# A change to a kernel

A Trainium2 kernel in raw Bass. Each change is traced through the code before it is run; then its result is given, and at the end why.

## The inputs

From the reference program:

~~~python
kernel_name = 'mk_xattn_seq_d2_seqx_r4_8b08bb'
~~~

The reference program's inputs, by name, type and shape:

~~~text
x: float32 [8, 112, 512]
ctx_2048: float32 [8, 375, 512]
mask_BxS2_bf1: bool [8, 375]
L0_xattn_ln1_w: float32 [512]
L0_xattn_ln1_b: float32 [512]
L0_xattn_q_w: float32 [512, 512]
L0_xattn_q_b: float32 [512]
L0_xattn_k_w: float32 [512, 512]
L0_xattn_k_b: float32 [512]
L0_xattn_v_w: float32 [512, 512]
L0_xattn_v_b: float32 [512]
L0_xattn_cproj_w: float32 [512, 512]
L0_xattn_cproj_b: float32 [512]
L0_xattn_ln2_w: float32 [512]
L0_xattn_ln2_b: float32 [512]
L0_xattn_fc_w: float32 [512, 2048]
L0_xattn_fc_b: float32 [2048]
L0_xattn_proj_w: float32 [2048, 512]
L0_xattn_proj_b: float32 [512]
L1_xattn_ln1_scale: float32 [512]
L1_xattn_ln1_offset: float32 [512]
L1_xattn_wq1: float32 [512, 2048]
L1_xattn_bq1: float32 [2048]
L1_xattn_wk1: float32 [512, 2048]
L1_xattn_bk1: float32 [2048]
L1_xattn_wv1: float32 [512, 2048]
L1_xattn_bv1: float32 [2048]
L1_xattn_wo1: float32 [2048, 512]
L1_xattn_bo1: float32 [512]
L1_xattn_bias_k1: float32 [1, 1, 16, 128]
L1_xattn_bias_v1: float32 [1, 1, 16, 128]
L1_xattn_ln2_scale: float32 [512]
L1_xattn_ln2_offset: float32 [512]
L1_xattn_wq2: float32 [512, 2048]
L1_xattn_bq2: float32 [2048]
L1_xattn_wk2: float32 [512, 2048]
L1_xattn_bk2: float32 [2048]
L1_xattn_wv2: float32 [512, 2048]
L1_xattn_bv2: float32 [2048]
L1_xattn_wo2: float32 [2048, 512]
L1_xattn_bo2: float32 [512]
L1_xattn_bias_k2: float32 [1, 1, 16, 128]
L1_xattn_bias_v2: float32 [1, 1, 16, 128]
L1_xattn_ln_mlp_scale: float32 [512]
L1_xattn_ln_mlp_offset: float32 [512]
L1_xattn_w_fc1: float32 [512, 2048]
L1_xattn_b_fc1: float32 [2048]
L1_xattn_w_fc2: float32 [2048, 512]
L1_xattn_b_fc2: float32 [512]
~~~

## The kernel

This version passes the check below. Parts that the changes do not touch are left out, as marked.

~~~python
from contextlib import ExitStack
import concourse.bass as bass
from concourse import mybir
F32 = mybir.dt.float32
F32R = mybir.dt.float32r
U8 = mybir.dt.uint8
ACT = mybir.ActivationFunctionType
ALU = mybir.AluOpType
AX_X = mybir.AxisListType.X
ds = bass.ds
P = 128
NB = 8
LQ = 112
LK = 375
KW = LK + 1
D = 512
DT = D // P
ROWS = NB * LQ
RT = ROWS // P
HALF = ROWS // 2
KEY_TILES = [(0, 128), (128, 128), (256, LK - 256)]
GROUPS = 4
PAIRS = NB // 2
NT = 4
# ... lines 25 to 30 left out
A_L1, B_L1, PER_LAYER = 7, 5, 8
A_M1, B_M1 = A_L1 + 2 * PER_LAYER, B_L1 + 2 * PER_LAYER
N_A, N_B = A_M1 + 4, B_M1 + 4
# ... lines 34 to 40 stand in the diff
    def __init__(self, layer, sub, tile0, unit0, batch0):
# ... lines 42 to 48 stand in the diff
        return self.unit0 + self.sub * (tile - self.tile0)
    def vals(self):
        return [n if i < 2 else n + self.layer for i, (_, n) in enumerate(KEY_TILES)]
class Place:
    def __init__(self, att, a, group, pair, parity, final=False):
        self.att, self.a, self.group, self.pair, self.parity = att, a, group, pair, parity
        self.b = 2 * pair + parity
        self.swap = isinstance(self.b, int) and self.b == NB - 1
        self.final_pair = final
        self.final = final and self.swap
        blocks = a * GROUPS + group
        self.batch = att.batch0 + blocks * NB + self.b
        self.same_parity = att.batch0 // 2 + blocks * PAIRS + pair
# ... lines 62 to 67 stand in the diff
        if self.swap:
            return Place(self.att, self.a, self.group + 1, 0, 0)
        if self.parity:
            return Place(self.att, self.a, self.group, self.pair + 1, 0, self.final_pair)
        return Place(self.att, self.a, self.group, self.pair, 1, self.final_pair)
    def key(self, t):
        if t < NT:
            return self, t
        return None if self.final else (self.next(), t - NT)
# ... lines 77 to 84 left out
    def column(self, kind, t):
        if self.att.layer == 0:
            return kind[0] + t
        return N_CB1 * self.a + kind[1] + NT * self.group + t
ATT0 = Attention(0, SUB0, 0, 0, 0)
ATT1 = Attention(1, 1, NB * NT, NB * NT * SUB0, NB)
def wait(eng, sem, value):
    if isinstance(value, int) and value <= 0:
        return
# ... lines 94 to 100 stand in the diff
            return ctx.enter_context(nc.sbuf_tensor(name, shape, dt))
        def sem(name):
            return ctx.enter_context(nc.semaphore(name))
        ctx_t = sb("ctx_t", [P, DT, NB * KW])
# ... lines 105 to 108 left out
        xk = [sb(f"xk_{s}", [P, 32], F32R) for s in ("hi", "lo")]
        bias_row = sb("bias_row", [P, D])
        mask_u8 = sb("mask_u8", [LQ, NB * LK], U8)
        key_cap = sb("key_cap", [LQ, LK])
        act_t = [sb(f"act_t_{s}", [P, DT, ROWS], F32R) for s in ("hi", "lo")]
        w_raw = [sb(f"w_raw_{s}", [P, DT, D]) for s in "ab"]
        w = [[sb(f"w_{s}_{h}", [P, DT, D], F32R) for h in ("hi", "lo")] for s in "ab"]
        cs = [[sb(f"cs{i}_{h}", [P, DT * CHUNK_MAX], F32R) for h in ("hi", "lo")] for i in range(2)]
        q = [[sb(f"q{i}_{h}", [P, NT * LQ], F32R) for h in ("hi", "lo")] for i in range(2)]
        v = [sb(f"v{i}", [P, 3, D]) for i in range(2)]
# ... lines 119 to 126 stand in the diff
        std = sb("std", [P, RT])
        rstd = sb("rstd", [P, RT])
# ... lines 129 to 135 left out
        ps_t = [bank(f"ps_t{i}") for i in range(2)]
        ps_o = [bank(f"ps_o{i}") for i in range(2)]
        ps_y = [ps_k, ps_v]
        start_in, ctx_in_sem, vecs_in = sem("start_in"), sem("ctx_in"), sem("vecs_in")
        vec_t, vec_ev, vec_split, xv_diff, xv_out = (sem(n) for n in ("vec_t", "vec_ev", "vec_split", "xv_diff", "xv_out"))
# ... lines 141 to 143 left out
        w_lo = [sem(f"w_lo_{s}") for s in "ab"]
        ln_stat, ln_agg, ln_eps, ln_std, ln_rstd, ln_xhat, ln_turn, ln_act, ln_hi, ln_lo = (
            sem("ln_" + n) for n in ("stat", "agg", "eps", "std", "rstd", "xhat", "turn", "act", "hi", "lo"))
        bias_in, bias_add = sem("bias_in"), sem("bias_add")
        q_mm, q_act, q_hi, q_lo = (sem("q_" + n) for n in ("mm", "act", "hi", "lo"))
        q_out = [sem(f"q_out{i}") for i in range(2)]
        q_in = [sem(f"q_in{i}") for i in range(2)]
        cs_hi, cs_lo = sem("cs_hi"), sem("cs_lo")
        k_mm, k_hi, k_lo, k_extra = sem("k_mm"), sem("k_hi"), sem("k_lo"), sem("k_extra")
        v_mm, v_ev = sem("v_mm"), sem("v_ev")
        xv_in = [sem(f"xv_in{i}") for i in range(2)]
        s_mm, s_cap, s_max, s_exp, s_rcp, s_norm = (
# ... lines 156 to 189 stand in the diff
            mlp(1, 2, 4, 15 * RT)
            mlp(1, 3, 4, 16 * RT)
        def batches(eng, att, a, prologue, one_batch):
            def pair(group, p, final=False):
# ... lines 194 to 202 left out
            with eng.Fori(0, GROUPS - 1) as group:
                with eng.Fori(0, PAIRS - 1) as p:
                    pair(group, p)
                pair(group, PAIRS - 1)
# ... lines 207 to 215 stand in the diff
            return col_b if att.layer else col_a
        @block.sync
        def _(sp):
            def load_block(slot, n):
                if not exists(slot, n):
                    return
                wait(sp, w_lo[slot], 4 * n)
                src = (blocks_a, blocks_b)[slot][ds(n, 1)].rearrange("o p f -> (o p) f")
                sp.dma_start(w_raw[slot][:].rearrange("p k n -> p (k n)"), src).then_inc(w_in[slot], 16)
            def ln(e, x0):
                wait(sp, bias_add, RT * e)
                sp.dma_start(bias_row[:], row_bias[ds(e, 1), :].partition_broadcast(P)).then_inc(bias_in, 16)
            def query(layer, a, group, slot, n, step):
                for i in range(2 * NT):
# ... lines 230 to 236 stand in the diff
            def load_q(place):
                wait(sp, s_mm, place.att.units_before(place.tile - NT))
                for s in range(2):
                    src = q_scr[s][ds(place.group, 1), ds(place.b, 1)].rearrange("g b p f -> (g b p) f")
                    sp.dma_start(q[place.parity][s][:].bitcast(F32), src).then_inc(q_in[place.parity], 16)
# ... lines 242 to 245 left out
            def attend(att, a):
# ... lines 247 to 253 left out
                def one_batch(place):
                    after = None if place.final else place.next()
                    if after:
                        load_q(after)
                    if place.swap:
# ... lines 259 to 289 stand in the diff
                if isinstance(fg, int) and m == 1 and fg == 3:
                    for r in range(RT):
                        sp.wait_ge(x_add, x0 + r + 1)
                        sp.dma_start(out[r * P:(r + 1) * P, :], x[:, r, :]).then_inc(stored, 16)
                    sp.wait_ge(stored, 16 * RT)
            sp.dma_start(x[:], x_in.rearrange("(r p) d -> p r d", p=P)).then_inc(start_in, 16)
            sp.dma_start(ident[:], eye).then_inc(vecs_in, 16)
            sp.dma_start(prob[0][0:N_CA, 0:P], vec_a).then_inc(vecs_in, 16)
            sp.dma_start(prob[0][:, P:2 * P], vec_b).then_inc(vecs_in, 16)
            sp.dma_start(prob[0][0:32, 2 * P:3 * P], value_rows).then_inc(vecs_in, 16)
            sp.dma_start(prob[0][0:32, 3 * P:4 * P], value_bias_rows).then_inc(vecs_in, 16)
            sp.dma_start(mask_u8[:], mask_in.partition_broadcast(LQ)).then_inc(vecs_in, 16)
# ... lines 302 to 312 stand in the diff
                pool.wait_ge(bias_in, 16 * e + 16)
# ... lines 314 to 336 stand in the diff
                def one_batch(place):
                    for t in range(NT):
                        tile = place.key(t + att.key_ahead)
                        if att.layer == 1 and tile:
# ... lines 341 to 350 stand in the diff
                if not exists(slot, n):
                    return
                act.wait_ge(w_in[slot], 16 * n + 16)
                for s in subs:
                    if free:
                        act.wait_ge(*free(s))
                    act.activation(w[slot][0][:, :, s * P:(s + 1) * P], w_raw[slot][:, :, s * P:(s + 1) * P],
                                   ACT.Identity).then_inc(w_hi[slot], 1)
            def ln(e, x0):
                act.wait_ge(ln_eps, e + 1)
# ... lines 361 to 373 stand in the diff
                    t, half = i // 2, i % 2
                    col = (N_CB1 * a + C_BQ1 if layer else C_BQ0) + NT * group + t
                    act.wait_ge(q_mm, 8 * step + i + 1)
                    wait(act, q_lo, 8 * step + i - 1)
                    act.sem_inc(act_waited, 1)
# ... lines 379 to 381 left out
            def attend(att, a):
# ... lines 383 to 391 left out
                def value(place, i):
                    n = KEY_TILES[i][1]
                    act.wait_ge(v_mm, 3 * place.batch + i + 1)
                    wait(act, av_mm, att.units_before(place.tile - NT))
                    act.activation(v[place.parity][0:n, i, :], ps_v[0:n, :], ACT.Identity).then_inc(v_ev, 1)
# ... lines 397 to 401 left out
                def exp(place, t, j):
                    unit, buf = place.unit + sub * t + j, (j if layer == 0 else t) % 2
                    act.wait_ge(s_max, unit + 1)
                    wait(act, t_mm, unit - 1)
                    src = ps_s[buf] if layer else prob[buf]
# ... lines 407 to 425 stand in the diff
                    exp(*place.at(0, 0, 1))
                    turned(place, 0, 0)
                def one_batch(place):
                    for t in range(NT):
                        for j in range(sub):
# ... lines 431 to 433 left out
                                exp(*place.at(t, j, 2))
                            if place.swap and j == sub - 1:
# ... lines 436 to 450 stand in the diff
                        u = 12 * (4 * m + fg) + 4 * c + f
                        col = (C_FC0, C_FC1)[m] + 4 * fg + f
                        act.wait_ge(h_mm, u + 1)
                        wait(act, h_lo, u - 1)
                        act.sem_inc(act_waited, 1)
                        act.activation(prob[f % 2][:, 0:nr], ps_s[f % 2][:, 0:nr],
                                       ACT.Gelu if m else ACT.Gelu_apprx_tanh,
# ... lines 458 to 467 stand in the diff
                if not exists(slot, n):
                    return
                for s in subs:
                    dve.wait_ge(w_hi[slot], 4 * n + s + 1)
# ... lines 472 to 484 stand in the diff
                    dve.bn_aggr(mean_var[:, r, :], stats[:, r, :]).then_inc(ln_agg, 1)
# ... lines 486 to 490 left out
                def normalized(r):
                    wait(dve, ln_turn, RT * e + r - 1)
# ... lines 493 to 511 stand in the diff
                    dve.wait_ge(q_hi, 8 * step + i + 1)
                    dve.tensor_tensor(lo, prob[half][:, 0:HALF], hi, ALU.subtract).then_inc(q_lo, 1)
                split_lo(slot, n + 1, range(4))
            def attend(att, a):
                sub, layer = att.sub, att.layer
                def context_hi(place):
                    wait(dve, k_mm, place.tile - NT)
                    dve.tensor_copy(cs[place.parity][0][:, 0:DT * KW].rearrange("p (k n) -> p k n", k=DT),
                                    ctx_t[:, :, ds(place.b * KW, KW)]).then_inc(cs_hi, 1)
# ... lines 521 to 546 left out
                def normalize(place, t, j):
                    unit, buf = place.unit + sub * t + j, (j if layer == 0 else t) % 2
                    dve.wait_ge(s_exp, unit + 1)
                    dve.reciprocal(prob_rcp[0:LQ, buf:buf + 1], prob_sum[0:LQ, buf:buf + 1]).then_inc(s_rcp, 1)
# ... lines 551 to 569 stand in the diff
                    if layer == 0:
# ... lines 571 to 578 left out
                def one_batch(place):
                    for t in range(NT):
                        for j in range(sub):
# ... lines 582 to 589 left out
                            if j == att.key_slot and place.key(t + att.key_ahead):
                                key_lo(*place.key(t + att.key_ahead))
                            if (t, j) == att.context_slot and place.after(2):
# ... lines 593 to 610 stand in the diff
                    wait(dve, y_mm, x0 + MLP_CHUNKS[0][1] // P if c == 2 else x0)
                    for f in range(4):
                        u = 12 * (4 * m + fg) + 4 * c + f
                        hi, lo = (cs[c % 2][s][:, f * CHUNK_MAX:f * CHUNK_MAX + nr] for s in range(2))
                        dve.wait_ge(h_act, u + 1)
                        dve.tensor_copy(hi, prob[f % 2][:, 0:nr]).then_inc(h_hi, 1)
                        dve.wait_ge(h_hi, u + 1)
                        dve.tensor_tensor(lo, prob[f % 2][:, 0:nr], hi, ALU.subtract).then_inc(h_lo, 1)
# ... lines 619 to 625 stand in the diff
                hidden(2)
                split_lo(0, na + 1, range(4))
                add_chunk(1)
                add_chunk(2)
                split_lo(1, nb + 1, range(4))
# ... lines 631 to 642 left out
            extra = [t.rearrange("p (a c) -> p a c", a=2) for t in (xk[0][:], xk[1][:])]
# ... lines 644 to 657 stand in the diff
                (w_h, w_l), (m_h, m_l) = stationary, moving
                pe.matmul(out, w_h, m_h, start=first, stop=False)
                pe.matmul(out, w_h, m_l, start=False, stop=False)
                return pe.matmul(out, w_l, m_h, start=False, stop=last)
            def ln(e, x0):
# ... lines 663 to 670 left out
            def query(layer, a, group, slot, n, step):
                pe.wait_ge(ln_lo, RT * (2 + a if layer else 0) + RT)
                for i in range(2 * NT):
# ... lines 674 to 681 left out
                    last.then_inc(q_mm, 1)
            def attend(att, a):
                sub, layer = att.sub, att.layer
# ... lines 685 to 713 stand in the diff
                        pe.wait_ge(k_lo, place.tile + t + 1)
                        if layer:
                            pe.wait_ge(k_extra, place.tile + t + 1 - att.tile0)
                    if (t, j) == (0, 0):
                        pe.wait_ge(q_in[place.parity], 32 * place.same_parity + 32)
# ... lines 719 to 723 left out
                def turn(place, t, j):
# ... lines 725 to 730 left out
                    last.then_inc(t_mm, 1)
                def weighted(place, t, j):
                    unit, buf = place.unit + sub * t + j, (j if layer == 0 else t) % 2
                    if (t, j) == (0, 0):
                        pe.wait_ge(v_ev, 3 * place.batch + 3)
                        if layer:
                            pe.wait_ge(xv_in[place.parity], 16 * place.block + 16)
                        wait(pe, o_ev, NT * (place.batch - 1))
                    pe.wait_ge(t_ev, unit + 1)
                    rows = slice(0, P) if layer else slice(HD0 * j, HD0 * (j + 1))
                    for i, n in enumerate(att.vals()):
                        last = pe.matmul(ps_o[place.parity][rows, t * LQ:(t + 1) * LQ],
                                         v[place.parity][0:n, i, t * P + rows.start:t * P + rows.stop],
                                         prob_t[buf][0:n, i * LQ:(i + 1) * LQ], start=(i == 0), stop=(i == 2))
# ... lines 745 to 754 stand in the diff
                    for unit in range(1, att.score_ahead):
                        scores(*place.at(0, 0, unit))
                    turn(place, 0, 0)
                def one_batch(place):
                    for t in range(NT):
                        for j in range(sub):
                            if place.at(t, j, 1):
# ... lines 762 to 786 stand in the diff
                    for f in range(4):
                        u = 12 * (4 * m + fg) + 4 * c + f
                        pe.wait_ge(w_lo[0], 4 * na + f + 1)
                        wait(pe, h_act, u - 1)
# ... lines 791 to 813 left out
            pe.wait_ge(vecs_in, 16 * 6)
# ... lines 815 to 821 stand in the diff
    from concourse.bass_utils import run_bass_kernel_spmd
    g = {name: np.asarray(value) for name, value in inputs.items()}
    l0, l1 = (lambda n: g["L0_xattn_" + n]), (lambda n: g["L1_xattn_" + n])
    def blocks(weight):
        rows, columns = weight.shape
# ... lines 827 to 866 left out
~~~

## The check

Each version is built for the chip and then run in the instruction-level simulator with its race detector on. The run must end, and the outputs must be finite and agree with the reference within bounds. A version can fail by a data race, a semaphore race, a deadlock, NaN or inf, wrong values, a read of memory that it has not written, or a refusal by the build. The simulator fills memory that was never written with NaN and refuses most reads of bytes that still belong to an earlier tile.

## Change 1, to the kernel above

~~~diff
--- before.py
+++ after.py
@@ -34,7 +34,9 @@
 C_BQ0, C_BK0, C_BV0, C_FC0, C_FC1, C_LN = 0, 4, 8, 12, 28, 44
 N_CA = C_LN + 8 * 5
 C_BQ1, C_BK1, C_BV1, C_XK1, N_CB1 = 0, 16, 32, 48, 64
-OUT_CHUNKS = [(0, 4), (4, 3)]
+OUT_CHUNKS = [(0, 3), (3, 3), (6, 2)]
+CHUNK_FREE = [-(-(b0 + nb) * LQ // P) for b0, nb in OUT_CHUNKS]
+CHUNK_OF = [min(c for c, (b0, nb) in enumerate(OUT_CHUNKS) if (r + 1) * P <= (b0 + nb) * LQ) for r in range(RT)]
 MLP_CHUNKS = [(0, 384), (384, 256), (640, 256)]
 CHUNK_MAX = 384
 class Attention:
@@ -42,7 +44,11 @@
         self.layer, self.sub = layer, sub
         self.tile0, self.unit0, self.batch0 = tile0, unit0, batch0
         self.score_ahead = 3 if layer == 0 else 2
-        self.key_ahead, self.key_slot = (2, 2) if layer == 0 else (3, 0)
+        self.key_ahead = 2 if layer == 0 else 3
+        self.key_parts = {2: (0, 2), 3: (2, DT)} if layer == 0 else {0: (0, DT)}
+        self.key_slot = max(self.key_parts)
+        self.value_parts = {(t, j): (t - 1, *part) for t in range(1, NT)
+                            for j, part in ({0: (0, 2), 1: (2, DT)} if layer == 0 else {0: (0, DT)}).items()}
         self.context_slot = (2, 0) if layer == 0 else (1, 0)
         self.keys = LK if layer == 0 else KW
     def units_before(self, tile):
@@ -62,6 +68,7 @@
         self.block = blocks
         self.tile = self.batch * NT
         self.unit = att.units_before(self.tile)
+        self.stores = blocks * PAIRS + pair
         self.block_a = A_K0 if att.layer == 0 else A_L1 + 2 + PER_LAYER * a + group
         self.block_b = B_V0 if att.layer == 0 else B_L1 + 2 + PER_LAYER * a + group
     def next(self):
@@ -94,7 +101,7 @@
     eng.wait_ge(sem, value)
 def build(nc, x_in, ctx_in, mask_in, blocks_a, blocks_b, vec_a, vec_b, value_rows, value_bias_rows, row_bias, eye, out):
     q_scr = [nc.dram_tensor(f"q_{s}_scratch", [GROUPS, NB, P, NT * LQ], F32).ap() for s in ("hi", "lo")]
-    o_scr = [nc.dram_tensor(f"o_{s}_scratch", [GROUPS, NT, P, ROWS], F32).ap() for s in ("hi", "lo")]
+    o_scr = nc.dram_tensor("o_scratch", [GROUPS, NB, P, NT * LQ], F32).ap()
     xv_scr = nc.dram_tensor("extra_value_scratch", [2, GROUPS, D], F32).ap()
     with ExitStack() as ctx:
         def sb(name, shape, dt=F32):
@@ -119,8 +126,7 @@
         k = [[sb(f"k{i}_{h}", [P, KW], F32R) for h in ("hi", "lo")] for i in range(2)]
         prob = [sb(f"prob{i}", [P, D]) for i in range(2)]
         prob_t = [sb(f"prob_t{i}", [P, 3 * LQ]) for i in range(2)]
-        o = sb("o", [P, D])
-        o_split = [sb(f"o_{h}", [P, NT * LQ], F32R) for h in ("hi", "lo")]
+        o = [sb(f"o{i}", [P, D]) for i in range(2)]
         stats = sb("stats", [P, RT, 6])
         mean_var = sb("mean_var", [P, RT, 2])
         var_eps = sb("var_eps", [P, RT])
@@ -156,34 +162,38 @@
             sem("s_" + n) for n in ("mm", "cap", "max", "exp", "rcp", "norm"))
         cap_half, cap_full = sem("cap_half"), sem("cap_full")
         t_mm, t_ev, av_mm = sem("t_mm"), sem("t_ev"), sem("av_mm")
-        o_ev, o_hi, o_lo, o_out = sem("o_ev"), sem("o_hi"), sem("o_lo"), sem("o_out")
-        o_in = [sem(f"o_in{i}") for i in range(2)]
+        o_ev, o_hi, o_lo = sem("o_ev"), sem("o_hi"), sem("o_lo")
+        o_out = [sem(f"o_out{i}") for i in range(2)]
+        first_in, first_hi, first_lo = (sem("first_" + n) for n in ("in", "hi", "lo"))
+        p_in = [sem(f"p_in{i}") for i in range(len(OUT_CHUNKS))]
+        p_hi, p_lo = sem("p_hi"), sem("p_lo")
         y_mm, x_add = sem("y_mm"), sem("x_add")
         h_mm, h_act, h_hi, h_lo = (sem("h_" + n) for n in ("mm", "act", "hi", "lo"))
         stored = sem("stored")
         act_waited, dve_waited, pool_waited, sp_waited = (sem(n + "_waited") for n in ("act", "dve", "pool", "sp"))
         block = ctx.enter_context(nc.Block())
-        def schedule(eng, ln, query, attend, project, mlp, projected=None):
+        def schedule(eng, ln, contexts, query, attend, project, mlp):
             ln(0, 0)
+            contexts(ATT0, 0)
             query(0, 0, 0, 0, A_Q0, 0)
             attend(ATT0, 0)
             project(0, 0, 0, 0, A_O0, 0, 0)
             ln(1, RT)
             mlp(0, 0, 1, RT)
-            with eng.Fori(1, 4) as fg:
+            with eng.Fori(1, 3) as fg:
                 mlp(0, fg, 1, RT * (fg + 1))
+            mlp(0, 3, 1, RT * 4, True)
             with eng.Fori(0, 2) as a:
                 ln(2 + a, 5 * RT + 4 * RT * a)
+                contexts(ATT1, a)
                 with eng.Fori(0, GROUPS // 2) as half:
                     for slot, first in ((0, A_L1), (1, B_L1)):
                         query(1, a, 2 * half + slot, slot, PER_LAYER * a + half + first, 1 + 4 * a + 2 * half + slot)
                 attend(ATT1, a)
-                with eng.Fori(0, GROUPS // 2) as half:
-                    for slot, first in ((0, A_L1 + 6), (1, B_L1 + 6)):
-                        project(1, a, 2 * half + slot, slot, PER_LAYER * a + half + first,
-                                1 + 4 * a + 2 * half + slot, 5 * RT + 4 * RT * a + 2 * RT * half + RT * slot)
-                if projected:
-                    projected(a)
+                for group in range(GROUPS):
+                    slot = group % 2
+                    project(1, a, group, slot, PER_LAYER * a + group // 2 + (B_L1 if slot else A_L1) + 6,
+                            1 + 4 * a + group, 5 * RT + 4 * RT * a + RT * group)
             ln(4, 13 * RT)
             with eng.Fori(0, 2) as fg:
                 mlp(1, fg, 4, 13 * RT + RT * fg)
@@ -207,9 +217,18 @@
             with eng.Fori(0, PAIRS - 1) as p:
                 pair(GROUPS - 1, p)
             pair(GROUPS - 1, PAIRS - 1, final=True)
-        V_SLOTS = [{(1, 1): 0, (2, 1): 1, (3, 1): 2}, {(1, 0): 0, (2, 0): 1, (3, 0): 2}]
+        def value_ends(att, t, j):
+            i, _, end = att.value_parts.get((t, j), (None, 0, 0))
+            return i if end == DT else None
         def mlp_block(m, fg):
             return (A_M0, A_M1)[m] + fg, (B_M0, B_M1)[m] + fg
+        def landing(c):
+            return cs[c // 2][c % 2][:, 0:OUT_CHUNKS[c][1] * NT * LQ].bitcast(F32)
+        def split_place(part, c):
+            b0, nb = OUT_CHUNKS[c]
+            return act_t[part][:, :, b0 * LQ:(b0 + nb) * LQ].rearrange("p t (b r) -> p b t r", b=nb)
+        def skip(*_):
+            return
         def exists(slot, n):
             return not isinstance(n, int) or n < (N_A, N_B)[slot]
         def cols(att):
@@ -230,7 +249,7 @@
                     t, half = i // 2, i % 2
                     sp.wait_ge(q_lo, 8 * step + i + 1)
                     for s in range(2):
-                        src = cs[half][s][:, 0:HALF].bitcast(F32).rearrange("p (b r) -> p b r", b=NB // 2)
+                        src = q[half][s][:].bitcast(F32).rearrange("p (b r) -> p b r", b=NB // 2)
                         dst = q_scr[s][ds(group, 1), half * 4:half * 4 + 4, :, t * LQ:(t + 1) * LQ]
                         sp.dma_start(dst.rearrange("o b p r -> p (o b) r"), src).then_inc(q_out[half], 16)
                 load_block(slot, n + 2)
@@ -259,31 +278,33 @@
                         if after:
                             load_extra_value(after, 0)
                         load_block(0, place.block_a + 2)
-                        if after or att.layer == 0:
-                            load_block(1, place.block_b + 2)
-                    sp.wait_ge(o_lo, place.batch + 1)
-                    for s in range(2):
-                        dst = o_scr[s][ds(place.group, 1), :, :, ds(place.b * LQ, LQ)].rearrange("g h p r -> p (g h) r")
-                        sp.dma_start(dst, o_split[s][:].bitcast(F32).rearrange("p (h r) -> p h r", h=NT)).then_inc(o_out, 16)
+                        load_block(1, place.block_b + 2)
+                    if att.layer == 0:
+                        return
+                    if place.final_pair and place.parity == 0:
+                        for i in range(2):
+                            sp.wait_ge(o_out[i], 16 * place.stores)
+                        for t in range(NT):
+                            src = o_scr[0, :, :, t * LQ:(t + 1) * LQ].rearrange("b p r -> p b r")
+                            dst = act_t[1][:, t, :].bitcast(F32).rearrange("p (b r) -> p b r", b=NB)
+                            sp.dma_start(dst, src).then_inc(first_in, 16)
+                    sp.wait_ge(o_ev, NT * place.batch + NT)
+                    dst = o_scr[ds(place.group, 1), ds(place.b, 1)].rearrange("g b p f -> (g b p) f")
+                    sp.dma_start(dst, o[place.parity][:, 0:NT * LQ]).then_inc(o_out[place.parity], 16)
                     if place.swap and after:
                         load_extra_value(after, 1)
                 batches(sp, att, a, prologue, one_batch)
             def project(layer, a, group, slot, n, step, x0):
-                for c, (r0, nr) in enumerate(OUT_CHUNKS):
-                    wait(sp, y_mm, x0 - RT + r0 + nr)
-                    sp.sem_inc(sp_waited, 1)
-                    sp.wait_ge(o_out, 32 * NB * (1 + 4 * (a + 1) if layer else 1))
-                    sp.sem_inc(sp_waited, 1)
-                    for s in range(2):
-                        src = o_scr[s][ds(group, 1), :, :, r0 * P:(r0 + nr) * P].rearrange("g h p r -> p (g h) r")
-                        sp.dma_start(act_t[s][:, :, r0 * P:(r0 + nr) * P].bitcast(F32), src).then_inc(o_in[c], 16)
-                    if c == 0 and layer:
-                        load_block(1 - slot, n - B_L1 + A_L1 + 2 if slot else n - A_L1 + B_L1 + 1)
-                if layer == 0:
-                    load_block(slot, n + 2)
-            def projected(a):
-                load_block(1, B_L1 + 9 + PER_LAYER * a)
-            def mlp(m, fg, e, x0):
+                if layer and group + 1 < GROUPS:
+                    for i in range(2):
+                        sp.wait_ge(o_out[i], 16 * PAIRS * GROUPS * (a + 1))
+                    for c, (b0, nb) in enumerate(OUT_CHUNKS):
+                        if group:
+                            sp.wait_ge(p_lo, 3 * (3 * a + group - 1) + c + 1)
+                        src = o_scr[group + 1, b0:b0 + nb].rearrange("b p f -> p b f")
+                        sp.dma_start(landing(c).rearrange("p (b f) -> p b f", b=nb), src).then_inc(p_in[c], 16)
+                load_block(slot, n + 2)
+            def mlp(m, fg, e, x0, last=False):
                 na, nb = mlp_block(m, fg)
                 load_block(0, na + 2)
                 load_block(1, nb + 2)
@@ -302,11 +323,11 @@
             load_block(0, 0)
             load_block(1, 0)
             sp.dma_start(ctx_t[:].rearrange("p k n -> p (k n)"), ctx_in).then_inc(ctx_in_sem, 16)
+            sp.wait_ge(xv_diff, 1)
+            sp.dma_start(xv_scr.rearrange("a g (t n) -> (a g t) n", n=P), key_cap[0:32, 0:P]).then_inc(xv_out, 16)
             load_block(0, 1)
             load_block(1, 1)
-            sp.wait_ge(xv_diff, 1)
-            sp.dma_start(xv_scr.rearrange("a g (t n) -> (a g t) n", n=P), key_cap[0:32, 0:P]).then_inc(xv_out, 16)
-            schedule(sp, ln, query, attend, project, mlp, projected)
+            schedule(sp, ln, skip, query, attend, project, mlp)
         @block.gpsimd
         def _(pool):
             def ln(e, x0):
@@ -314,23 +335,38 @@
                 for r in range(RT):
                     pool.wait_ge(ln_xhat, RT * e + r + 1)
                     pool.tensor_tensor(x[:, r, :], x[:, r, :], bias_row[:], ALU.add).then_inc(bias_add, 1)
+            def context_lo(place):
+                pool.wait_ge(cs_hi, place.batch + 1)
+                pool.tensor_tensor(cs[place.parity][1][:, 0:DT * KW].rearrange("p (k n) -> p k n", k=DT),
+                                   ctx_t[:, :, ds(place.b * KW, KW)],
+                                   cs[place.parity][0][:, 0:DT * KW].rearrange("p (k n) -> p k n", k=DT),
+                                   ALU.subtract).then_inc(cs_lo, 1)
+            def contexts(att, a):
+                if att.layer == 0:
+                    pool.wait_ge(ctx_in_sem, 16)
+                else:
+                    pool.wait_ge(y_mm, 5 * RT + 4 * RT * a)
+                    pool.sem_inc(pool_waited, 1)
+                for place in (Place(att, a, 0, 0, 0), Place(att, a, 0, 0, 1)):
+                    pool.tensor_copy(cs[place.parity][0][:, 0:DT * KW].rearrange("p (k n) -> p k n", k=DT),
+                                     ctx_t[:, :, ds(place.b * KW, KW)]).then_inc(cs_hi, 1)
+                    context_lo(place)
             def attend(att, a):
-                def context_lo(place):
-                    pool.wait_ge(cs_hi, place.batch + 1)
-                    pool.tensor_tensor(cs[place.parity][1][:, 0:DT * KW].rearrange("p (k n) -> p k n", k=DT),
-                                       ctx_t[:, :, ds(place.b * KW, KW)],
-                                       cs[place.parity][0][:, 0:DT * KW].rearrange("p (k n) -> p k n", k=DT),
-                                       ALU.subtract).then_inc(cs_lo, 1)
                 def extra_key(place, t):
                     col = 16 * place.a + NT * place.group + t
                     wait(pool, s_mm, att.units_before(place.tile + t - 1))
                     pool.sem_inc(pool_waited, 1)
                     pool.tensor_copy(k[t % 2][0][:, LK:KW], xk[0][:, ds(col, 1)])
                     pool.tensor_copy(k[t % 2][1][:, LK:KW], xk[1][:, ds(col, 1)]).then_inc(k_extra, 1)
+                def output(place):
+                    rows = ds(place.b * LQ, LQ)
+                    z = o[place.parity][:, 0:NT * LQ].rearrange("p (t r) -> p t r", t=NT)
+                    pool.wait_ge(o_ev, NT * place.batch + NT)
+                    pool.sem_inc(pool_waited, 1)
+                    pool.tensor_copy(act_t[0][:, :, rows], z).then_inc(o_hi, 1)
+                    pool.wait_ge(o_hi, place.batch + 1)
+                    pool.tensor_tensor(act_t[1][:, :, rows], z, act_t[0][:, :, rows], ALU.subtract).then_inc(o_lo, 1)
                 def prologue(place):
-                    pool.wait_ge(ctx_in_sem, 16)
-                    context_lo(place)
-                    context_lo(place.next())
                     if att.layer == 1:
                         for t in range(att.key_ahead):
                             extra_key(place, t)
@@ -341,10 +377,11 @@
                             extra_key(*tile)
                         if t == att.context_slot[0] and place.after(2):
                             context_lo(place.after(2))
+                    if att.layer == 0:
+                        output(place)
                 batches(pool, att, a, prologue, one_batch)
-            skip = lambda *_: None
             pool.wait_ge(vec_split, 2)
-            schedule(pool, ln, skip, attend, skip, skip)
+            schedule(pool, ln, contexts, skip, attend, skip, skip)
         @block.scalar
         def _(act):
             def split_hi(slot, n, subs, free):
@@ -361,13 +398,16 @@
                 act.activation(std[:], var_eps[:], ACT.Sqrt).then_inc(ln_std, 1)
                 for r in range(RT):
                     act.wait_ge(ln_turn, RT * e + r + 1)
-                    wait(act, ln_lo, RT * e + r)
+                    wait(act, ln_lo, RT * e + r - 1)
                     act.sem_inc(act_waited, 1)
                     for c in range(DT):
-                        last = act.activation(o[:, c * P:(c + 1) * P], ps_t[r % 2][:, c * P:(c + 1) * P], ACT.Identity,
+                        last = act.activation(o[r % 2][:, c * P:(c + 1) * P], ps_t[r % 2][:, c * P:(c + 1) * P], ACT.Identity,
                                               bias=col_a[:, ds(C_LN + 8 * e + 4 + c, 1)],
                                               scale=col_a[:, ds(C_LN + 8 * e + c, 1)])
                     last.then_inc(ln_act, 1)
+                if isinstance(e, int) and e == 0:
+                    split_hi(0, 0, range(4), None)
+                    split_hi(1, 0, range(4), None)
             def query(layer, a, group, slot, n, step):
                 scale = float((HD1 if layer else HD0) ** -0.5)
                 for i in range(2 * NT):
@@ -407,19 +447,30 @@
                     act.activation(prob[buf][0:LQ, 0:att.keys], src[0:LQ, 0:att.keys], ACT.Exp,
                                    bias=max_neg[0:LQ, buf:buf + 1],
                                    accum_out=prob_sum[0:LQ, buf:buf + 1]).then_inc(s_exp, 1)
-                def output(place):
-                    act.wait_ge(av_mm, att.units_before(place.tile + NT))
-                    wait(act, o_lo, place.batch)
+                def output(place, t):
+                    act.wait_ge(av_mm, att.units_before(place.tile + t + 1))
+                    if t == 0:
+                        if layer == 0:
+                            wait(act, o_lo, place.batch - 1)
+                        else:
+                            wait(act, o_out[place.parity], 16 * place.stores)
                     act.sem_inc(act_waited, 1)
-                    for t in range(NT):
-                        act.activation(o[:, t * LQ:(t + 1) * LQ], ps_o[place.parity][:, t * LQ:(t + 1) * LQ],
-                                       ACT.Identity, bias=cols(att)[:, ds(place.column((C_BV0, C_BV1), t), 1)])\
-                            .then_inc(o_ev, 1)
+                    act.activation(o[place.parity][:, t * LQ:(t + 1) * LQ], ps_o[place.parity][:, t * LQ:(t + 1) * LQ],
+                                   ACT.Identity, bias=cols(att)[:, ds(place.column((C_BV0, C_BV1), t), 1)])\
+                        .then_inc(o_ev, 1)
+                def first_outputs(t):
+                    if t == 0:
+                        act.wait_ge(first_in, 16 * NT * (a + 1))
+                    act.activation(act_t[0][:, t, :], act_t[1][:, t, :].bitcast(F32), ACT.Identity).then_inc(first_hi, 1)
                 def prologue(place):
-                    for i in range(3):
-                        value(place, i)
+                    if layer == 0:
+                        for i in range(3):
+                            value(place, i)
                     key_hi(place, 0)
                     key_hi(place, 1)
+                    if layer == 1:
+                        for i in range(3):
+                            value(place, i)
                     exp(place, 0, 0)
                     if layer == 1:
                         key_hi(place, 2)
@@ -436,15 +487,25 @@
                                 split_hi(0, place.block_a + 1, [t], lambda s: (k_mm, place.tile + s + 1))
                             if j == att.key_slot and place.key(t + att.key_ahead):
                                 key_hi(*place.key(t + att.key_ahead))
-                            if (t, j) in V_SLOTS[layer] and not place.final:
-                                value(place.next(), V_SLOTS[layer][t, j])
+                            if value_ends(att, t, j) is not None and not place.final:
+                                value(place.next(), value_ends(att, t, j))
+                            if t and j == 0:
+                                output(place, t - 1)
                             if place.swap and (t, j) == (0, 0):
                                 split_hi(1, place.block_b + 1, range(4), lambda s: (v_mm, 3 * place.batch + 3))
-                    output(place)
+                            if layer == 1 and place.final:
+                                first_outputs(t)
+                    output(place, NT - 1)
                 batches(act, att, a, prologue, one_batch)
             def project(layer, a, group, slot, n, step, x0):
+                if layer and group + 1 < GROUPS:
+                    for c in range(len(OUT_CHUNKS)):
+                        act.wait_ge(p_in[c], 16 * (3 * a + group + 1))
+                        act.wait_ge(y_mm, x0 + CHUNK_FREE[c])
+                        act.activation(split_place(0, c), landing(c).rearrange("p (b t r) -> p b t r", t=NT, r=LQ),
+                                       ACT.Identity).then_inc(p_hi, 1)
                 split_hi(slot, n + 1, range(4), lambda s: (y_mm, x0 + RT))
-            def mlp(m, fg, e, x0):
+            def mlp(m, fg, e, x0, last=False):
                 na, nb = mlp_block(m, fg)
                 for c, (r0, nr) in enumerate(MLP_CHUNKS):
                     for f in range(4):
@@ -458,10 +519,8 @@
                                        bias=col_a[:, ds(col, 1)]).then_inc(h_act, 1)
                 split_hi(0, na + 1, range(4), lambda s: (h_mm, 12 * (4 * m + fg) + 8 + s + 1))
                 split_hi(1, nb + 1, range(4), lambda s: (y_mm, x0 + RT))
-            split_hi(0, 0, range(4), None)
-            split_hi(1, 0, range(4), None)
             act.wait_ge(vec_ev, 4)
-            schedule(act, ln, query, attend, project, mlp)
+            schedule(act, ln, skip, query, attend, project, mlp)
         @block.vector
         def _(dve):
             def split_lo(slot, n, subs):
@@ -472,13 +531,13 @@
                     part = slice(s * P, (s + 1) * P)
                     dve.tensor_tensor(w[slot][1][:, :, part], w_raw[slot][:, :, part], w[slot][0][:, :, part],
                                       ALU.subtract).then_inc(w_lo[slot], 1)
+            def statistics(r):
+                dve.bn_stats(stats[:, r, :], x[:, r, :]).then_inc(ln_stat, 1)
             def ln(e, x0):
-                for r in range(RT):
-                    if isinstance(e, int) and e == 0:
-                        dve.wait_ge(start_in, 16)
-                    else:
-                        dve.wait_ge(x_add, x0 - RT + r + 1)
-                    dve.bn_stats(stats[:, r, :], x[:, r, :]).then_inc(ln_stat, 1)
+                if isinstance(e, int) and e == 0:
+                    dve.wait_ge(start_in, 16)
+                    for r in range(RT):
+                        statistics(r)
                 dve.wait_ge(ln_stat, RT * e + RT)
                 dve.sem_inc(dve_waited, 1)
                 for r in range(RT):
@@ -493,19 +552,23 @@
                     dve.tensor_scalar(prob[r % 2][:], x[:, r, :], mean_var[:, r, 0:1], rstd[:, r:r + 1],
                                       ALU.subtract, ALU.mult).then_inc(ln_xhat, 1)
                 normalized(0)
+                normalized(1)
                 for r in range(RT):
-                    if r + 1 < RT:
-                        normalized(r + 1)
-                    z = o[:].rearrange("p (k n) -> p k n", k=DT)
+                    z = o[r % 2][:].rearrange("p (k n) -> p k n", k=DT)
                     dve.wait_ge(ln_act, RT * e + r + 1)
                     dve.tensor_copy(act_t[0][:, :, r * P:(r + 1) * P], z).then_inc(ln_hi, 1)
+                    if r + 2 < RT:
+                        normalized(r + 2)
                     dve.wait_ge(ln_hi, RT * e + r + 1)
                     dve.tensor_tensor(act_t[1][:, :, r * P:(r + 1) * P], z, act_t[0][:, :, r * P:(r + 1) * P],
                                       ALU.subtract).then_inc(ln_lo, 1)
+                if isinstance(e, int) and e == 0:
+                    split_lo(0, 0, range(4))
+                    split_lo(1, 0, range(4))
             def query(layer, a, group, slot, n, step):
                 for i in range(2 * NT):
                     t, half = i // 2, i % 2
-                    hi, lo = (cs[half][s][:, 0:HALF] for s in range(2))
+                    hi, lo = (q[half][s][:] for s in range(2))
                     dve.wait_ge(q_act, 8 * step + i + 1)
                     wait(dve, q_out[half], 32 * (4 * step + t))
                     dve.tensor_copy(hi, prob[half][:, 0:HALF]).then_inc(q_hi, 1)
@@ -551,19 +614,11 @@
                     dve.wait_ge(s_rcp, unit + 1)
                     dve.tensor_scalar(prob[buf][0:LQ, 0:att.keys], prob[buf][0:LQ, 0:att.keys],
                                       prob_rcp[0:LQ, buf:buf + 1], None, ALU.mult).then_inc(s_norm, 1)
-                def output(place):
-                    dve.wait_ge(o_ev, NT * place.batch + NT)
-                    wait(dve, o_out, 32 * place.batch)
-                    dve.tensor_copy(o_split[0][:], o[:, 0:NT * LQ]).then_inc(o_hi, 1)
-                    dve.wait_ge(o_hi, place.batch + 1)
-                    dve.tensor_tensor(o_split[1][:], o[:, 0:NT * LQ], o_split[0][:], ALU.subtract).then_inc(o_lo, 1)
+                def first_outputs(t):
+                    dve.wait_ge(first_hi, NT * a + t + 1)
+                    dve.tensor_tensor(act_t[1][:, t, :], act_t[1][:, t, :].bitcast(F32), act_t[0][:, t, :],
+                                      ALU.subtract).then_inc(first_lo, 1)
                 def prologue(place):
-                    if layer == 0:
-                        dve.wait_ge(ctx_in_sem, 16)
-                    for half in range(2):
-                        dve.wait_ge(q_out[half], 32 * NT * (1 + 4 * (a + 1) if layer else 1))
-                    context_hi(place)
-                    context_hi(place.next())
                     key_lo(place, 0)
                     key_lo(place, 1)
                     maximum(place, 0, 0)
@@ -593,18 +648,28 @@
                                 context_hi(place.after(2))
                             if place.swap and (t, j) == (0, 0):
                                 split_lo(1, place.block_b + 1, range(4))
-                    output(place)
+                            if layer == 1 and place.final:
+                                first_outputs(t)
                 batches(dve, att, a, prologue, one_batch)
-            def add_y(r, e, x0):
+            def add_y(r, e, x0, last):
                 dve.wait_ge(y_mm, x0 + r + 1)
                 dve.wait_ge(bias_add, RT * e + r + 1)
                 wait(dve, x_add, x0 + r + 1 - RT)
                 dve.tensor_tensor(x[:, r, :], ps_y[r % 2][:], x[:, r, :], ALU.add).then_inc(x_add, 1)
+                if last:
+                    dve.wait_ge(x_add, x0 + r + 1)
+                    statistics(r)
             def project(layer, a, group, slot, n, step, x0):
+                more = layer and group + 1 < GROUPS
                 for r in range(RT):
-                    add_y(r, 2 + a if layer else 0, x0)
+                    add_y(r, 2 + a if layer else 0, x0, not more)
+                    if more and r + 1 in CHUNK_FREE:
+                        c = CHUNK_FREE.index(r + 1)
+                        dve.wait_ge(p_hi, 3 * (3 * a + group) + c + 1)
+                        dve.tensor_tensor(split_place(1, c), landing(c).rearrange("p (b t r) -> p b t r", t=NT, r=LQ),
+                                          split_place(0, c), ALU.subtract).then_inc(p_lo, 1)
                 split_lo(slot, n + 1, range(4))
-            def mlp(m, fg, e, x0):
+            def mlp(m, fg, e, x0, last=False):
                 na, nb = mlp_block(m, fg)
                 def hidden(c):
                     r0, nr = MLP_CHUNKS[c]
@@ -619,7 +684,7 @@
                 def add_chunk(c):
                     r0, nr = MLP_CHUNKS[c]
                     for r in range(r0 // P, (r0 + nr) // P):
-                        add_y(r, e, x0)
+                        add_y(r, e, x0, last)
                 hidden(0)
                 hidden(1)
                 add_chunk(0)
@@ -644,14 +709,11 @@
             dve.tensor_copy(extra[0], by_layer[0][:, :, C_XK1:N_CB1]).then_inc(vec_split, 1)
             dve.wait_ge(vec_split, 1)
             dve.tensor_tensor(extra[1], by_layer[0][:, :, C_XK1:N_CB1], extra[0], ALU.subtract).then_inc(vec_split, 1)
-            dve.wait_ge(vecs_in, 16 * 6)
             dve.tensor_tensor(key_cap[0:32, 0:P], prob[0][0:32, 2 * P:3 * P], prob[0][0:32, 3 * P:4 * P],
                               ALU.subtract).then_inc(xv_diff, 1)
-            split_lo(0, 0, range(4))
-            split_lo(1, 0, range(4))
             dve.wait_ge(xv_out, 16)
             dve.wait_ge(xv_diff, 1)
-            schedule(dve, ln, query, attend, project, mlp)
+            schedule(dve, ln, skip, query, attend, project, mlp)
         @block.tensor
         def _(pe):
             def product(out, stationary, moving, first, last):
@@ -685,29 +747,33 @@
                 def context_ready(place):
                     pe.wait_ge(cs_hi, place.batch + 1)
                     pe.wait_ge(cs_lo, place.batch + 1)
-                def key(place, t):
+                def key(place, t, part=(0, DT)):
                     tile = place.tile + t
-                    if t == 0:
-                        context_ready(place)
-                    pe.wait_ge(w_lo[0], 4 * place.block_a + t + 1)
-                    wait(pe, k_lo, tile)
-                    for c in range(DT):
+                    if part[0] == 0:
+                        if t == 0:
+                            context_ready(place)
+                        pe.wait_ge(w_lo[0], 4 * place.block_a + t + 1)
+                        wait(pe, k_lo, tile)
+                    for c in range(*part):
                         last = product(ps_k[:, 0:KW],
                                        [w[0][s][:, c, t * P:(t + 1) * P] for s in range(2)],
                                        [cs[place.parity][s][:, c * KW:(c + 1) * KW] for s in range(2)],
                                        c == 0, c == DT - 1)
-                    last.then_inc(k_mm, 1)
-                def value(place, i):
-                    if i == 0:
-                        context_ready(place)
-                        pe.wait_ge(w_lo[1], 4 * place.block_b + 4)
-                    wait(pe, v_ev, 3 * place.batch + i)
+                    if part[1] == DT:
+                        last.then_inc(k_mm, 1)
+                def value(place, i, start=0, end=DT):
+                    if start == 0:
+                        if i == 0:
+                            context_ready(place)
+                            pe.wait_ge(w_lo[1], 4 * place.block_b + 4)
+                        wait(pe, v_ev, 3 * place.batch + i)
                     k0, n = KEY_TILES[i]
-                    for c in range(DT):
+                    for c in range(start, end):
                         last = product(ps_v[0:n, :],
                                        [cs[place.parity][s][:, c * KW + k0:c * KW + k0 + n] for s in range(2)],
                                        [w[1][s][:, c, :] for s in range(2)], c == 0, c == DT - 1)
-                    last.then_inc(v_mm, 1)
+                    if end == DT:
+                        last.then_inc(v_mm, 1)
                 def scores(place, t, j):
                     unit, buf = place.unit + sub * t + j, (j if layer == 0 else t) % 2
                     if j == 0:
@@ -745,10 +811,14 @@
                     last.then_inc(av_mm, 1)
                 def prologue(place):
                     pe.wait_ge(q_act, 8 * (1 + 4 * (a + 1) if layer else 1))
-                    for i in range(3):
-                        value(place, i)
+                    if layer == 0:
+                        for i in range(3):
+                            value(place, i)
                     key(place, 0)
                     key(place, 1)
+                    if layer == 1:
+                        for i in range(3):
+                            value(place, i)
                     scores(place, 0, 0)
                     if layer == 1:
                         key(place, 2)
@@ -762,25 +832,29 @@
                                 turn(*place.at(t, j, 1))
                             if place.at(t, j, att.score_ahead):
                                 scores(*place.at(t, j, att.score_ahead))
-                            if j == att.key_slot and place.key(t + att.key_ahead):
-                                key(*place.key(t + att.key_ahead))
+                            if j in att.key_parts and place.key(t + att.key_ahead):
+                                key(*place.key(t + att.key_ahead), att.key_parts[j])
                             weighted(place, t, j)
-                            if (t, j) in V_SLOTS[layer] and not place.final:
-                                value(place.next(), V_SLOTS[layer][t, j])
+                            if (t, j) in att.value_parts and not place.final:
+                                value(place.next(), *att.value_parts[t, j])
                 batches(pe, att, a, prologue, one_batch)
             def bank_read(r, x0):
                 wait(pe, x_add, x0 + r - 1 if r else x0)
             def project(layer, a, group, slot, n, step, x0):
                 pe.wait_ge(w_lo[slot], 4 * n + 4)
-                for c, (r0, nr) in enumerate(OUT_CHUNKS):
-                    pe.wait_ge(o_in[c], 32 * step + 32)
-                    for r in range(r0, r0 + nr):
-                        bank_read(r, x0)
-                        for t in range(NT):
-                            last = product(ps_y[r % 2][:], [act_t[s][:, t, r * P:(r + 1) * P] for s in range(2)],
-                                           [w[slot][s][:, t, :] for s in range(2)], t == 0, t == NT - 1)
-                        last.then_inc(y_mm, 1)
-            def mlp(m, fg, e, x0):
+                if layer == 0:
+                    pe.wait_ge(o_lo, NB)
+                elif group == 0:
+                    pe.wait_ge(first_lo, NT * (a + 1))
+                for r in range(RT):
+                    if layer and group:
+                        pe.wait_ge(p_lo, 3 * (3 * a + group - 1) + CHUNK_OF[r] + 1)
+                    bank_read(r, x0)
+                    for t in range(NT):
+                        last = product(ps_y[r % 2][:], [act_t[s][:, t, r * P:(r + 1) * P] for s in range(2)],
+                                       [w[slot][s][:, t, :] for s in range(2)], t == 0, t == NT - 1)
+                    last.then_inc(y_mm, 1)
+            def mlp(m, fg, e, x0, last=False):
                 na, nb = mlp_block(m, fg)
                 def up(c):
                     r0, nr = MLP_CHUNKS[c]
@@ -815,7 +889,7 @@
             pe.wait_ge(cleared, 1)
             pe.transpose(ps_t[0][:, 0:N_CA], prob[0][0:N_CA, 0:P], ident[0:N_CA, 0:N_CA])
             pe.transpose(ps_t[1][:, 0:P], prob[0][:, P:2 * P], ident[:]).then_inc(vec_t, 1)
-            schedule(pe, ln, query, attend, project, mlp)
+            schedule(pe, ln, skip, query, attend, project, mlp)
 def kernel(**inputs):
     import numpy as np
     import concourse.bacc as bacc
~~~

### Trace

**Step 1. Hunks in order.**
- Constants: `OUT_CHUNKS` becomes batch ranges; `CHUNK_FREE` and `CHUNK_OF` are new.
- `Attention`: `key_parts` and `value_parts` split the layer 0 key and value matmuls; `key_slot` becomes 3 there.
- `Place.stores` is added; `o_scr` is one tensor, laid out by (group, batch); `o_split` goes, `o` is doubled.
- Semaphores: `o_out` per parity, plus `first_*` and `p_*`.
- `schedule`: a `contexts` hook, the flag `last` on `mlp(0, 3)`, static projection groups in layer 1.
- SP: query staging in `q`; stores from `o`; `first_in` and landing DMAs; `load_block` simplified; `xv_out` earlier.
- Pool: fills the first two contexts; splits layer 0 outputs into `act_t`.
- ACT: `o[r % 2]` in LN, output per t, `first_outputs`, projection splits, first weight split moved.
- DVE: statistics moved into `add_y`, LN reordered, output split gone, projection low parts.
- PE: partial keys and values, prologue order, projection waits.

**Step 2. Chunk arithmetic.** Batches end at rows 336, 672 and 896. `CHUNK_FREE` is [3, 6, 7]; `CHUNK_OF` is 0, 0, 1, 1, 1, 2, 2. Tile 2 (rows 256 to 383) needs chunk 1, which is right. A chunk is overwritten only after `act.wait_ge(y_mm, x0 + CHUNK_FREE[c])`, so every tile that reads its rows is finished. The largest landing is 3·448 = 1344 elements against 1536 in a `cs` buffer. The views have three free dims, matching the three 3-D patterns the Trainium skill gives for a Vector two-tensor instruction.

**Step 3. Do the landing DMAs collide with anything?** Group 0 waits for `o_out[i]` at 256·(a+1), 16 stores per parity, so PE has left `cs`. A later group waits for `p_lo` of that chunk: `3 * (3 * a + group - 1) + c + 1`. ACT waits for `p_in[c]` at 16·(3a+group+1), one DMA in flight per semaphore. The skill's warning about two DMAs sharing a semaphore is respected.

**Step 4. First group of layer 1.** At the final pair, parity 0, `stores` is 16a+15, so both parities have 15 stores of this a complete. Four DMAs fill `act_t[1]`; ACT waits for 64·(a+1); DVE waits for `first_hi` per t and subtracts in place; PE waits for `first_lo` at 4·(a+1). Query reads of `act_t` are long finished. Every byte is written before it is read.

**Step 5. Does `cs_hi` have two incrementers that can mix?** Pool makes increments 1 and 2 of a layer pass; DVE follows for later batches after `wait(dve, k_mm, place.tile - NT)`, for which PE had needed `cs_hi` and `cs_lo`. At layer 1, Pool waits for `y_mm` at 35 or 63, past every DVE increment. The order is causal. DVE's removed `ctx_in_sem` wait is covered through Pool and PE. The landings read in `cs` are covered by the same `y_mm` wait, since PE had waited for `p_lo`.

**Step 6. Query staging in `q`.** [P, 448] holds HALF = 448. The reuse wait is `wait(dve, q_out[half], 32 * (4 * step + t))`. The SP prologue that orders `load_q` behind `q_out` is left out; reading `q_scr` demands that same order.

**Step 7. LN and statistics.** `o[r % 2]` is rewritten after `ln_lo` r-1, which covers r-2. Statistics come from the layer 0 project, from `mlp(0, 3, ..., True)` and from the last group of each a: five sets of seven, matching `RT * e + RT`. `normalized(2)` needs turn 0 only, so no cycle arises. `xv_out` is issued before `load_block(0, 1)`, whose `w_lo` now comes after DVE's `xv_out` wait; that move avoids the deadlock. DVE's removed `vecs_in` wait is plausibly covered by PE's wait and the evacuation of the vectors, whose lines are partly left out.

**Step 8. Weight blocks.** Each use of n loads n+2; the last K/V place of an a loads block_b+2 as well, and projections load n+2 on their own slot. Each load waits for the preceding split. No block is missed or loaded twice.

**Step 9. Split keys and values.** `c == 0` and `c == DT - 1` are absolute, and `ps_k` and `ps_v` are separate banks, so another bank's start cannot clear their bits. Key t+2 ends at (t, 3), and its first score comes at (t+1, 1). ACT and DVE follow at `key_slot` 3. Context reuse still waits for all four keys of the same parity.

**Step 10. Layer 0 output.** ACT writes `o[parity]` after `o_lo` batch-1, which covers batch-2. Pool waits for `o_ev` 4·batch+4, then for `o_hi`; PE waits for `o_lo` at 8. A negative wait value at batch 0 has a printed counterpart in `NT * (place.batch - 1)`.

**Step 11. Output per t and the bank of `ps_o`.** Earlier, `output` waited for `av_mm` at `units_before(place.tile + NT)`: PE had finished that parity's bank. Now `output(place, t - 1)` runs at (t, 0) after `av_mm` at `units_before(place.tile + t + 1)` with its own t, meaning tile t-1 only. It reads `ps_o[place.parity][:, (t-1)*LQ : t*LQ]`.

Meanwhile PE's `weighted(place, t, j)` writes `ps_o[place.parity][rows, t * LQ:(t + 1) * LQ]`. A row of 448 fp32 is 1792 bytes, so both lie in one 2 KiB bank. For t = 1, ACT reads columns 0 to 111 while PE writes 112 to 223.

**Step 12. Does anything hold PE back?** At (t, 0) `weighted` waits for `t_ev` of unit (t, 0). The first tile's `turned` stands in the prologue with the same one-ahead pattern as `turn(*place.at(t, j, 1))`; the exact later slot is left out. The `o_ev` wait sits only under `(t, j) == (0, 0)` and asks for `NT * (place.batch - 1)`, an earlier batch of this parity. No wait of PE names this place's `o_ev`. In layer 0, even if unit (t, 0) were late, units (t, 1) to (t, 3) have no such wait either. In layer 1 the write covers all 128 partitions, so the quadrants meet too.

The bytes are disjoint, so values are not mixed by address. But the Trainium skill's PSUM page says a TensorE write and a ScalarE read in one bank and quadrant at the same time raise a collision even at disjoint columns, with wrong data for the reader, and that nothing arbitrates. Ordering must go by bank and quadrant. This order is missing in every batch of layer 0 for t = 1, 2, 3.

**Step 13. Weighing.** Counts, landings, contexts and weight blocks close. The one open fault is ACT reading `ps_o[parity]` while PE fills the next columns of the same bank, met first in batch 0 of layer 0. A byte-exact detector could let it through, since the columns differ, so a pass stays possible. The forecast is a PSUM bank conflict.

Verdict before the run: it fails with a data race (chance of passing: 42 in 100).

### Result

The version failed with a data race.

~~~text
PsumBankConflict: PSUM bank conflict (core 0): Activation READ(ps_o0) and the earlier PE WRITE(ps_o0) both use PSUM bank 6, partitions 0-31, and nothing orders them: the earlier instruction is PE instruction #255 and engine Activation is only synchronized with PE instructions through #249.
Prior Instruction I-8929 :  PE Matmult out=[dt.float32@ps_o0_set+112:[[512, 32], [1, 112]]] in=[dt.float32@prob_t0_set+224:[[336, 119], [1, 112]], dt.float32@v0_set+1152:[[1536, 119], [1, 32]]] start_tensor_calc=False stop_tensor_calc=True tile_size=(128, 32) tile_position=(0, 0)  update:S[av_mm]++1
Current Instruction I-1783 : ACT Activation out=[dt.float32@o0_set:[[512, 128], [1, 112]]] in=[dt.float32@ps_o0_set:[[512, 128], [1, 112]], dt.float32@col_a_set+8:[[84, 128], [1, 1]], 1, 0] func=ActivationFunctionType.Identity  update:S[o_ev]++1
~~~

## Trying a fix

Steps 11 and 12 found it. PE instruction #255 writes ps_o0 columns 112 to 223 while I-1783 on ACT reads columns 0 to 111, synchronized only through #249. Alternating banks by tile, with an `o_ev` wait before each reuse, keeps the output per t.

~~~diff
--- before.py
+++ after.py
@@ -456,5 +456,5 @@
                             wait(act, o_out[place.parity], 16 * place.stores)
                     act.sem_inc(act_waited, 1)
-                    act.activation(o[place.parity][:, t * LQ:(t + 1) * LQ], ps_o[place.parity][:, t * LQ:(t + 1) * LQ],
+                    act.activation(o[place.parity][:, t * LQ:(t + 1) * LQ], ps_o[t % 2][:, t * LQ:(t + 1) * LQ],
                                    ACT.Identity, bias=cols(att)[:, ds(place.column((C_BV0, C_BV1), t), 1)])\
                         .then_inc(o_ev, 1)
@@ -802,9 +802,10 @@
                         if layer:
                             pe.wait_ge(xv_in[place.parity], 16 * place.block + 16)
-                        wait(pe, o_ev, NT * (place.batch - 1))
+                    if j == 0:
+                        wait(pe, o_ev, place.tile + t - 1)
                     pe.wait_ge(t_ev, unit + 1)
                     rows = slice(0, P) if layer else slice(HD0 * j, HD0 * (j + 1))
                     for i, n in enumerate(att.vals()):
-                        last = pe.matmul(ps_o[place.parity][rows, t * LQ:(t + 1) * LQ],
+                        last = pe.matmul(ps_o[t % 2][rows, t * LQ:(t + 1) * LQ],
                                          v[place.parity][0:n, i, t * P + rows.start:t * P + rows.stop],
                                          prob_t[buf][0:n, i * LQ:(i + 1) * LQ], start=(i == 0), stop=(i == 2))
~~~

Tile t and tile t-1 now use different banks. Before tile t, PE waits for `place.tile + t - 1` outputs, which includes tile t-2, across batches too since NT is even. ACT issues output t-2 at (t-1, 0), so no cycle appears. The wait value is -1 at the first tile, as `unit - 1` already is elsewhere. The remaining risk is a second fault in the large change, hidden by this early stop, perhaps near left-out lines. Chance of passing: 73 in 100.

The patched version passed the check.

The run confirms that the three edits close the conflict and that no second fault fails the check; it was not made on a chip. The patch cures the fault and keeps the output per t. It gives up the slack of a bank per parity: tile 0 now waits for the read of the preceding batch's tile 2. "ACT issues output t-2 at (t-1, 0)" fails for t = 1: `output(place, NT - 1)` follows the loop. "As `unit - 1` already is elsewhere" is borne out by the prologue's `exp(place, 0, 0)`: the loop calls `exp` two units ahead, so its `unit - 1` is at least 1 there. Another printed counterpart of a negative wait value is `NT * (place.batch - 1)`, which is -4 at batch 0.

## Why change 1 failed

The deciding rule, from the Trainium skill's PSUM page and the message, is order by bank and quadrant, not by address. Before the change, `act.wait_ge(av_mm, att.units_before(place.tile + NT))` stood before all four reads, and PE's next batch wrote the other parity's bank. The page measured collisions on trn2 with wrong reader data, so accesses that overlap in time could give wrong data on a chip; this version was not run on one.

The trace in hindsight. The forecast was right. Steps 11 and 12 decided it.

Step 7 is false in "Statistics come from the layer 0 project, from `mlp(0, 3, ..., True)` and from the last group of each a: five sets of seven": those are four; the fifth is `ln` at e = 0.

Step 12's remark on units (t, 1) to (t, 3) is a guess: `t_ev` could order later units behind ACT, and those lines are left out. Step 6 rests on the unseen SP prologue, step 7's `vecs_in` on "plausibly". Step 13's "met first in batch 0 of layer 0" is likely; the message prints no batch.

The result settles step 13's doubt: between two engines in PSUM the detector works by bank and quadrant, not bytes.

To carry over. When a PSUM read is moved in among the matmuls that fill its bank, check that each matmul into a bank and quadrant of the read is ordered either before or after the read, even when the columns are disjoint.
